# Layer-1 turned scores: the negated row maxima join through a selector matmul accumulated in PSUM, instead of rows sent by DMA into the query stack

A Trainium2 kernel in raw Bass, reviewed for correctness before it was run.

## The reference

~~~python
import numpy as np
import jax
import jax.numpy as jnp
def _softmax(x, axis=-1):
    return jax.nn.softmax(x, axis=axis)
def _gelu(x):
    return jax.nn.gelu(x, approximate=True)
def _silu(x):
    return jax.nn.silu(x)
def _sigmoid(x):
    return jax.nn.sigmoid(x)
def _layernorm(x, axis=-1, eps=1e-05):
    m = jnp.mean(x, axis=axis, keepdims=True)
    v = jnp.var(x, axis=axis, keepdims=True)
    return (x - m) / jnp.sqrt(v + eps)
def _scatter_add(tgt, idx, src, axis=0):
    return tgt.at[idx].add(src)
def _segment_sum(src, seg, n):
    return jax.ops.segment_sum(src, seg, n)
kernel_name = 'mk_xattn_ffn_d2_seqx_r8_9ae9b9'
def setup_inputs(seed: int=0):
    np.random.seed(seed)
    _w = jnp.asarray
    def _rec_inputs():
        import jax
        import jax.numpy as jnp
        _rk = jax.random.key(seed)
        x = -0.0002928 + 1 * jax.random.normal(jax.random.fold_in(_rk, 1), (8, 128, 128), jnp.float32)
        _lenS = 128 - jax.random.randint(jax.random.fold_in(_rk, 7), (8,), 0, max(1, 128 // 4) + 1, jnp.int32)
        _lenS2 = 128 - jax.random.randint(jax.random.fold_in(_rk, 8), (8,), 0, max(1, 128 // 4) + 1, jnp.int32)
        _ctx_1024P = jax.random.normal(jax.random.fold_in(_rk, 11), (8, 16, 128), jnp.float32)
        _ctx_1024c = jax.random.dirichlet(jax.random.fold_in(_rk, 511), 0.3 * jnp.ones((16,), jnp.float32), (8, 128))
        _ctx_1024t = jnp.einsum('bsk,bkd->bsd', _ctx_1024c, _ctx_1024P)
        _ctx_1024t = _ctx_1024t * jax.lax.rsqrt(jnp.mean(jnp.square(_ctx_1024t)) + 1e-12) * 0.953939
        ctx_1024 = -1.39393e-06 + 0.999914 * (_ctx_1024t + 0.3 * jax.random.normal(jax.random.fold_in(_rk, 611), (8, 128, 128), jnp.float32))
        _validS = jnp.arange(128)[None, :] < _lenS[:, None]
        _validS2 = jnp.arange(128)[None, :] < _lenS2[:, None]
        _causal = jnp.tril(jnp.ones((128, 128), dtype=bool))
        mask_1x1xSxS2_bk1 = jnp.broadcast_to(_validS2[0:1, None, None, :], (1, 1, 128, 128))
        return (x, ctx_1024, mask_1x1xSxS2_bk1)
    x, ctx_1024, mask_1x1xSxS2_bk1 = _rec_inputs()
    def _L0_xattn_setup():
        import jax, jax.numpy as jnp
        import numpy as np
        import math
        D_MODEL = 128
        NUM_HEADS = 16
        D_K = D_MODEL // NUM_HEADS
        SEQ = 512
        BATCH = 1
        NUM_BUCKETS = 32
        MAX_DISTANCE = 512
        def _relative_position_bucket(relative_position):
            n = jnp.maximum(-relative_position, 0)
            max_exact = NUM_BUCKETS // 2
            is_small = n < max_exact
            nf = jnp.maximum(n, 1).astype(jnp.float32)
            val_if_large = max_exact + (jnp.log(nf / max_exact) / math.log(MAX_DISTANCE / max_exact) * (NUM_BUCKETS - max_exact)).astype(jnp.int32)
            val_if_large = jnp.minimum(val_if_large, NUM_BUCKETS - 1)
            return jnp.where(is_small, n, val_if_large)
        key = jax.random.key(seed)
        ks = jax.random.split(key, 12)
        s = 1.0 / math.sqrt(D_MODEL)
        inp = {'query': jax.random.normal(ks[0], (BATCH, SEQ, D_MODEL), jnp.float32), 'key': jax.random.normal(ks[1], (BATCH, SEQ, D_MODEL), jnp.float32), 'value': jax.random.normal(ks[2], (BATCH, SEQ, D_MODEL), jnp.float32), 'mask': jnp.triu(jnp.ones((SEQ, SEQ), bool), k=1)[None, None], 'Wq': jax.random.normal(ks[3], (D_MODEL, D_MODEL), jnp.float32) * s, 'bq': jnp.zeros((D_MODEL,), jnp.float32), 'Wk': jax.random.normal(ks[4], (D_MODEL, D_MODEL), jnp.float32) * s, 'bk': jnp.zeros((D_MODEL,), jnp.float32), 'Wv': jax.random.normal(ks[5], (D_MODEL, D_MODEL), jnp.float32) * s, 'bv': jnp.zeros((D_MODEL,), jnp.float32), 'Wo': jax.random.normal(ks[6], (D_MODEL, D_MODEL), jnp.float32) * s, 'bo': jnp.zeros((D_MODEL,), jnp.float32), 'rpe_table': jax.random.normal(ks[7], (NUM_BUCKETS, NUM_HEADS), jnp.float32)}
        return inp
    _L0_xattn_all = _L0_xattn_setup()
    _L0_xattn_in = {k: v for k, v in _L0_xattn_all.items() if k in ('Wq', 'bq', 'Wk', 'bk', 'Wv', 'bv', 'Wo', 'bo', 'rpe_table')}
    del _L0_xattn_all
    def _L0_ffn_setup():
        import jax, jax.numpy as jnp
        import numpy as np
        D_MODEL, D_FF, RANK = (128, 512, 32)
        B, S = (4, 512)
        key = jax.random.key(seed)
        ks = jax.random.split(key, 7)
        return {'x': jax.random.normal(ks[0], (B, S, D_MODEL), dtype=jnp.float32), 'U1': jax.random.normal(ks[1], (D_MODEL, RANK), dtype=jnp.float32) * 0.02, 'V1': jax.random.normal(ks[2], (RANK, D_FF), dtype=jnp.float32) * 0.02, 'b1': jnp.zeros((D_FF,), dtype=jnp.float32), 'U2': jax.random.normal(ks[3], (D_FF, RANK), dtype=jnp.float32) * 0.02, 'V2': jax.random.normal(ks[4], (RANK, D_MODEL), dtype=jnp.float32) * 0.02, 'b2': jnp.zeros((D_MODEL,), dtype=jnp.float32)}
    _L0_ffn_all = _L0_ffn_setup()
    _L0_ffn_in = {k: v for k, v in _L0_ffn_all.items() if k in ('U1', 'V1', 'b1', 'U2', 'V2', 'b2')}
    del _L0_ffn_all
    def _L1_xattn_setup():
        import jax, jax.numpy as jnp
        import numpy as np
        N_HEAD = 16
        D_MODEL = 128
        D_K = D_MODEL // N_HEAD
        key = jax.random.key(seed)
        ks = jax.random.split(key, 11)
        B, S, D = (4, 256, D_MODEL)
        sc = 1.0 / np.sqrt(D)
        return {'Q': jax.random.normal(ks[0], (B, S, D), jnp.float32), 'K': jax.random.normal(ks[1], (B, S, D), jnp.float32), 'V': jax.random.normal(ks[2], (B, S, D), jnp.float32), 'Wq': jax.random.normal(ks[3], (N_HEAD, D, D_K), jnp.float32) * sc, 'bq': jnp.zeros((N_HEAD, D_K), jnp.float32), 'Wk': jax.random.normal(ks[4], (N_HEAD, D, D_K), jnp.float32) * sc, 'bk': jnp.zeros((N_HEAD, D_K), jnp.float32), 'Wv': jax.random.normal(ks[5], (N_HEAD, D, D_K), jnp.float32) * sc, 'bv': jnp.zeros((N_HEAD, D_K), jnp.float32), 'Wo': jax.random.normal(ks[6], (D, D), jnp.float32) * sc, 'bo': jnp.zeros((D,), jnp.float32)}
    _L1_xattn_all = _L1_xattn_setup()
    _L1_xattn_in = {k: v for k, v in _L1_xattn_all.items() if k in ('Wq', 'bq', 'Wk', 'bk', 'Wv', 'bv', 'Wo', 'bo')}
    del _L1_xattn_all
    def _L1_ffn_setup():
        import jax, jax.numpy as jnp
        import numpy as np
        B, L, D = (4, 128, 128)
        E, H, K = (16, 64, 8)
        EPS = 1e-12
        def _l2norm(v, axis=-1):
            n = jnp.sqrt(jnp.sum(v * v, axis=axis, keepdims=True))
            return v / jnp.maximum(n, EPS)
        if __name__ == '__main__':
            out = reference(**setup_inputs())
            print(out.shape)
        key = jax.random.key(seed)
        ks = jax.random.split(key, 8)
        s = lambda fan_in: 1.0 / np.sqrt(fan_in)
        return {'x': jax.random.normal(ks[0], (B, L, D), jnp.float32), 'gate_w': jax.random.normal(ks[1], (E, D), jnp.float32) * s(D), 'w_gate': jax.random.normal(ks[2], (E, D, H), jnp.float32) * s(D), 'w_up': jax.random.normal(ks[3], (E, D, H), jnp.float32) * s(D), 'w_down': jax.random.normal(ks[4], (E, H, D), jnp.float32) * s(H), 'sw_gate': jax.random.normal(ks[5], (D, H), jnp.float32) * s(D), 'sw_up': jax.random.normal(ks[6], (D, H), jnp.float32) * s(D), 'sw_down': jax.random.normal(ks[7], (H, D), jnp.float32) * s(H)}
    _L1_ffn_all = _L1_ffn_setup()
    _L1_ffn_in = {k: v for k, v in _L1_ffn_all.items() if k in ('gate_w', 'w_gate', 'w_up', 'w_down', 'sw_gate', 'sw_up', 'sw_down')}
    del _L1_ffn_all
    return {'x': x, 'ctx_1024': ctx_1024, 'mask_1x1xSxS2_bk1': mask_1x1xSxS2_bk1, 'L0_xattn_Wq': _L0_xattn_in['Wq'], 'L0_xattn_bq': _L0_xattn_in['bq'], 'L0_xattn_Wk': _L0_xattn_in['Wk'], 'L0_xattn_bk': _L0_xattn_in['bk'], 'L0_xattn_Wv': _L0_xattn_in['Wv'], 'L0_xattn_bv': _L0_xattn_in['bv'], 'L0_xattn_Wo': _L0_xattn_in['Wo'], 'L0_xattn_bo': _L0_xattn_in['bo'], 'L0_xattn_rpe_table': _L0_xattn_in['rpe_table'], 'L0_ffn_U1': _L0_ffn_in['U1'], 'L0_ffn_V1': _L0_ffn_in['V1'], 'L0_ffn_b1': _L0_ffn_in['b1'], 'L0_ffn_U2': _L0_ffn_in['U2'], 'L0_ffn_V2': _L0_ffn_in['V2'], 'L0_ffn_b2': _L0_ffn_in['b2'], 'L1_xattn_Wq': _L1_xattn_in['Wq'], 'L1_xattn_bq': _L1_xattn_in['bq'], 'L1_xattn_Wk': _L1_xattn_in['Wk'], 'L1_xattn_bk': _L1_xattn_in['bk'], 'L1_xattn_Wv': _L1_xattn_in['Wv'], 'L1_xattn_bv': _L1_xattn_in['bv'], 'L1_xattn_Wo': _L1_xattn_in['Wo'], 'L1_xattn_bo': _L1_xattn_in['bo'], 'L1_ffn_gate_w': _L1_ffn_in['gate_w'], 'L1_ffn_w_gate': _L1_ffn_in['w_gate'], 'L1_ffn_w_up': _L1_ffn_in['w_up'], 'L1_ffn_w_down': _L1_ffn_in['w_down'], 'L1_ffn_sw_gate': _L1_ffn_in['sw_gate'], 'L1_ffn_sw_up': _L1_ffn_in['sw_up'], 'L1_ffn_sw_down': _L1_ffn_in['sw_down']}
def reference(x, ctx_1024, mask_1x1xSxS2_bk1, L0_xattn_Wq, L0_xattn_bq, L0_xattn_Wk, L0_xattn_bk, L0_xattn_Wv, L0_xattn_bv, L0_xattn_Wo, L0_xattn_bo, L0_xattn_rpe_table, L0_ffn_U1, L0_ffn_V1, L0_ffn_b1, L0_ffn_U2, L0_ffn_V2, L0_ffn_b2, L1_xattn_Wq, L1_xattn_bq, L1_xattn_Wk, L1_xattn_bk, L1_xattn_Wv, L1_xattn_bv, L1_xattn_Wo, L1_xattn_bo, L1_ffn_gate_w, L1_ffn_w_gate, L1_ffn_w_up, L1_ffn_w_down, L1_ffn_sw_gate, L1_ffn_sw_up, L1_ffn_sw_down):
    import jax
    import jax.numpy as jnp
    def _L0_xattn_ref(query, key, value, mask, Wq, bq, Wk, bk, Wv, bv, Wo, bo, rpe_table):
        import jax, jax.numpy as jnp
        import numpy as np
        import math
        D_MODEL = 128
        NUM_HEADS = 16
        D_K = D_MODEL // NUM_HEADS
        SEQ = 512
        BATCH = 1
        NUM_BUCKETS = 32
        MAX_DISTANCE = 512
        def _relative_position_bucket(relative_position):
            n = jnp.maximum(-relative_position, 0)
            max_exact = NUM_BUCKETS // 2
            is_small = n < max_exact
            nf = jnp.maximum(n, 1).astype(jnp.float32)
            val_if_large = max_exact + (jnp.log(nf / max_exact) / math.log(MAX_DISTANCE / max_exact) * (NUM_BUCKETS - max_exact)).astype(jnp.int32)
            val_if_large = jnp.minimum(val_if_large, NUM_BUCKETS - 1)
            return jnp.where(is_small, n, val_if_large)
        B, S, _ = query.shape
        scale = jnp.sqrt(jnp.asarray(D_K, jnp.float32))
        def heads(x, W, b):
            return (x @ W + b).reshape(B, S, NUM_HEADS, D_K).transpose(0, 2, 1, 3)
        Q = heads(query, Wq, bq)
        K = heads(key, Wk, bk)
        V = heads(value, Wv, bv)
        energy = jnp.einsum('bhqd,bhkd->bhqk', Q, K) / scale
        pos = jnp.arange(S)
        rel = pos[None, :] - pos[:, None]
        bucket = _relative_position_bucket(rel)
        bias = rpe_table[bucket]
        energy = energy + bias.transpose(2, 0, 1)[None]
        neg = jnp.finfo(energy.dtype).min
        energy = jnp.where(mask, neg, energy)
        attn = jax.nn.softmax(energy, axis=-1)
        x = jnp.einsum('bhqk,bhkd->bhqd', attn, V)
        x = x.transpose(0, 2, 1, 3).reshape(B, S, D_MODEL)
        return x @ Wo + bo
    def _L0_ffn_ref(x, U1, V1, b1, U2, V2, b2):
        import jax, jax.numpy as jnp
        import numpy as np
        D_MODEL, D_FF, RANK = (128, 512, 32)
        B, S = (4, 512)
        P = jnp.einsum('bsd,dr->bsr', x, U1)
        H = jax.nn.gelu(jnp.einsum('bsr,rf->bsf', P, V1) + b1)
        Q = jnp.einsum('bsf,fr->bsr', H, U2)
        return jnp.einsum('bsr,rd->bsd', Q, V2) + b2
    def _L1_xattn_ref(Q, K, V, Wq, bq, Wk, bk, Wv, bv, Wo, bo):
        import jax, jax.numpy as jnp
        import numpy as np
        N_HEAD = 16
        D_MODEL = 128
        D_K = D_MODEL // N_HEAD
        q = jnp.einsum('bsd,hdk->bhsk', Q, Wq) + bq[None, :, None, :]
        k = jnp.einsum('bsd,hdk->bhsk', K, Wk) + bk[None, :, None, :]
        v = jnp.einsum('bsd,hdk->bhsk', V, Wv) + bv[None, :, None, :]
        scale = 1.0 / jnp.sqrt(jnp.asarray(q.shape[-1], q.dtype))
        scores = jnp.einsum('bhqk,bhsk->bhqs', q, k) * scale
        attn = jax.nn.softmax(scores, axis=-1)
        ctx = jnp.einsum('bhqs,bhsk->bhqk', attn, v)
        B, H, Sq, dk = ctx.shape
        concat = ctx.transpose(0, 2, 1, 3).reshape(B, Sq, H * dk)
        return concat @ Wo + bo
    def _L1_ffn_ref(x, gate_w, w_gate, w_up, w_down, sw_gate, sw_up, sw_down):
        import jax, jax.numpy as jnp
        import numpy as np
        B, L, D = (4, 128, 128)
        E, H, K = (16, 64, 8)
        EPS = 1e-12
        def _l2norm(v, axis=-1):
            n = jnp.sqrt(jnp.sum(v * v, axis=axis, keepdims=True))
            return v / jnp.maximum(n, EPS)
        if __name__ == '__main__':
            out = reference(**setup_inputs())
            print(out.shape)
        b, l, d = x.shape
        xf = x.reshape(-1, d)
        logits = _l2norm(xf) @ _l2norm(gate_w).T
        scores = jax.nn.sigmoid(logits)
        topk_scores, topk_idx = jax.lax.top_k(scores, K)
        topk_w = topk_scores / jnp.sum(topk_scores, axis=-1, keepdims=True)
        combine = jnp.sum(jax.nn.one_hot(topk_idx, E, dtype=xf.dtype) * topk_w[..., None], axis=1)
        g = jnp.einsum('nd,edh->neh', xf, w_gate)
        u = jnp.einsum('nd,edh->neh', xf, w_up)
        y = jnp.einsum('neh,ehd->ned', jax.nn.silu(g) * u, w_down)
        routed = jnp.einsum('ned,ne->nd', y, combine)
        shared = jax.nn.silu(xf @ sw_gate) * (xf @ sw_up) @ sw_down
        return (routed + shared).reshape(b, l, d)
    x = x + _L0_xattn_ref(_layernorm(x, axis=-1), ctx_1024, ctx_1024, mask_1x1xSxS2_bk1, L0_xattn_Wq, L0_xattn_bq, L0_xattn_Wk, L0_xattn_bk, L0_xattn_Wv, L0_xattn_bv, L0_xattn_Wo, L0_xattn_bo, L0_xattn_rpe_table)
    x = x + _L0_ffn_ref(_layernorm(x, axis=-1), L0_ffn_U1, L0_ffn_V1, L0_ffn_b1, L0_ffn_U2, L0_ffn_V2, L0_ffn_b2)
    x = x + _L1_xattn_ref(_layernorm(x, axis=-1), ctx_1024, ctx_1024, L1_xattn_Wq, L1_xattn_bq, L1_xattn_Wk, L1_xattn_bk, L1_xattn_Wv, L1_xattn_bv, L1_xattn_Wo, L1_xattn_bo)
    x = x + _L1_ffn_ref(_layernorm(x, axis=-1), L1_ffn_gate_w, L1_ffn_w_gate, L1_ffn_w_up, L1_ffn_w_down, L1_ffn_sw_gate, L1_ffn_sw_up, L1_ffn_sw_down)
    return x
_drawn_inputs = setup_inputs
def setup_inputs(seed=0):
    import zlib
    import numpy as np
    out = dict(_drawn_inputs(seed))
    spreads = {'L0_xattn_bq': (0.0, 0.1),
     'L0_xattn_bk': (0.0, 0.1),
     'L0_xattn_bv': (0.0, 0.1),
     'L0_xattn_bo': (0.0, 0.1),
     'L0_ffn_b1': (0.0, 0.8),
     'L0_ffn_b2': (0.0, 0.317),
     'L1_xattn_bq': (0.0, 1.432),
     'L1_xattn_bk': (0.0, 2.0),
     'L1_xattn_bv': (0.0, 0.346),
     'L1_xattn_bo': (0.0, 0.322)}
    factors = {'L0_ffn_U1': 8.0, 'L0_ffn_V1': 8.0, 'L0_ffn_U2': 7.982, 'L0_ffn_V2': 7.765}
    for name, (base, spread) in spreads.items():
        noise = np.random.default_rng([zlib.crc32(name.encode()), seed]).standard_normal(out[name].shape)
        drawn = base * np.exp(spread * noise) if base else spread * noise
        out[name] = jnp.asarray(drawn.astype(out[name].dtype))
    for name, factor in factors.items():
        out[name] = (out[name] * factor).astype(out[name].dtype)
    return out
~~~

## The kernel before

This version passed the check below.

Parts that the change does not touch are left out, as marked.

~~~python
from contextlib import ExitStack
import numpy as np
import concourse.bass as bass
from concourse import mybir
F32 = mybir.dt.float32
BF16 = mybir.dt.bfloat16
U8 = mybir.dt.uint8
ACT = mybir.ActivationFunctionType
ALU = mybir.AluOpType
AX = mybir.AxisListType
BATCH, SEQ, D = 8, 128, 128
HEADS, DK = 16, 8
HALF = HEADS // 2
PAIRS = BATCH // 2
TOK = 2 * SEQ
FF, RANK = 512, 32
FCH = FF // 128
EXPERTS, HID, TOPK = 16, 64, 8
ECH = EXPERTS * HID // 128
BUCKETS, MAX_DISTANCE = 32, 512
REL = 2 * SEQ - 1
MASKED = float(2 ** 100)
LN_EPS, L2_EPS = 1e-5, 1e-12
GELU_C, GELU_A = 0.7978845608028654, 0.044715
SCALE = float(DK) ** -0.5
Q_PART = (0, 0, 0, 1, 1, 2)
K_PART = (0, 1, 2, 0, 1, 0)
PRODS = len(Q_PART)
HROWS = PRODS * DK
SROWS = 2 * HROWS
MROWS = SROWS + 6
VW = 32
def bass_xattn_ffn_moe(nc, x_d, ctx_d, mask_d, wqk_d, wv_d, wo_d, bqk_d, bv_d, rows_d, table_d, u1t_d, v1_d, b1_d,
                       u2t_d, v2_d, gate_d, wg_d, wu_d, wd_d, swd_d, ident_d, onehot_d, expsel_d, out_d):
    rel_d = nc.dram_tensor("rel_bias_scratch", (HEADS, REL + 1), F32, kind="Internal").ap()
    with ExitStack() as ctx:
        def sb(name, shape, dt=F32):
            return ctx.enter_context(nc.sbuf_tensor(name, shape, dt))
        sems = {}
        def sem(name):
            if name not in sems:
                sems[name] = ctx.enter_context(nc.semaphore(name))
            return sems[name]
        def after(eng, name, p, n=None, of=1):
            n = of if n is None else n
            v = p * of + n
            if not (isinstance(v, int) and v <= 0):
                eng.wait_ge(sem(name), v)
        def before(eng, name, p, of=1):
            if not (isinstance(p, int) and p == 0):
                eng.wait_ge(sem(name), p * of)
        bank = [ctx.enter_context(nc.psum_tensor(f"bank{i}", [128, 512], F32)) for i in range(8)]
        Y_BANK = bank[7]
        FRONT = ["xcT", "k0", "k1", "q0", "v0", "v1"]
        LATE = (["xn3T", "logit", "combT", "shared", "C10", "C11", "nmT10", "nmT11", "o1"]
                + [f"{n}{c}" for n in ("gu", "cb") for c in range(ECH)]
                + [f"{n}1{b}{c}" for n in "ST" for b in range(2) for c in range(4)])
        BODY = {
# ... lines 59 to 63 left out
        BANKS = {"m": bank[4:7], "s": bank[0:2], "t": bank[2:4]}
        SETUP = {"m": ["xcT", "rel0", "k0", "k1", "q0", "v0", "v1", "w1", "w2", "gateT"], "s": [], "t": []}
        def uses(ring, turn):
            if isinstance(turn, str) and turn == "setup":
                return SETUP[ring]
            if isinstance(turn, str):
                return [u for u in BODY[ring] if u in LATE]
            skip = LATE if isinstance(turn, int) and turn == 0 else FRONT if isinstance(turn, int) and turn == PAIRS - 1 else []
            names = [u for u in BODY[ring] if u not in skip]
            if ring == "m" and isinstance(turn, int) and turn == 0:
                names.remove("C00")
                names.remove("C01")
                names[0:1] = ["C00", "xcT", "C01"]
            return names
        def number(ring, name, turn):
            k, body = len(BANKS[ring]), BODY[ring]
            assert len(body) % k == 0
            n = uses(ring, turn).index(name)
            if isinstance(turn, str) and turn == "setup":
                return n % k, n // k
            if isinstance(turn, int) and turn == 0:
                n += len(SETUP[ring])
                return n % k, n // k
            n += len(SETUP[ring]) + len(uses(ring, 0))
            if isinstance(turn, str):
                n += len(body) * (PAIRS - 2) + len(uses(ring, PAIRS - 1))
                return n % k, n // k
            return n % k, turn * (len(body) // k) + (n // k - len(body) // k)
        def fill(pe, ring, name, turn):
            k, n = number(ring, name, turn)
            if not (isinstance(n, int) and n == 0):
                pe.wait_ge(sem(f"{ring}_free{k}"), n)
            return BANKS[ring][k]
        def filled(ins, ring, name, turn):
            ins.then_inc(sem(f"{ring}_full{number(ring, name, turn)[0]}"), 1)
        def read(eng, ring, name, turn):
            k, n = number(ring, name, turn)
            eng.wait_ge(sem(f"{ring}_full{k}"), n + 1)
            return BANKS[ring][k]
        def free(ins, ring, name, turn):
            ins.then_inc(sem(f"{ring}_free{number(ring, name, turn)[0]}"), 1)
        def freed(eng, ring, name, turn):
            k, n = number(ring, name, turn)
            eng.wait_ge(sem(f"{ring}_free{k}"), n + 1)
# ... lines 108 to 113 left out
        rowb = sb("rowb", [128, 3, 2, D])
        table = sb("table", [BUCKETS, HEADS])
        onehot = sb("onehot", [BUCKETS, REL + 1])
        u1t = sb("u1t", [RANK, D])
# ... lines 118 to 135 left out
        maskn = sb("maskn", [SEQ, SEQ])
        relrow = sb("relrow", [HEADS, REL + 1])
        biasq = sb("biasq", [SEQ, HALF, 2, SEQ])
        half = sb("half", [128, 4])
        x0 = sb("x0", [128, 2, D])
# ... lines 141 to 143 left out
        xout = sb("xout", [128, 2, D])
        xn = [sb(f"xn{n}", [128, 2, D]) for n in range(4)]
        xnT = [sb(f"xnT{n}", [128, TOK]) for n in range(4)]
        xcT = sb("xcT_sb", [128, 2, TOK])
        stats = sb("stats", [128, 4, 2, 6])
        mv = sb("mv", [128, 4, 2, 2])
        ve = sb("ve", [128, 4, 2])
        rstd = sb("rstd", [128, 4, 2])
        dummy = sb("tiny", [128, 4])
        qf = sb("qf", [128, 2, TOK])
        qr = sb("qr", [128, 2, TOK])
        qsp = sb("qsp", [128, 3, 2, TOK], BF16)
        kf = sb("kf", [128, 2, TOK])
        kr = sb("kr", [128, 2, TOK])
        ksp = sb("ksp", [128, 3, 2, TOK], BF16)
        qst = [sb("qst0", [SROWS, HALF, 2, TOK], BF16), sb("qst1", [MROWS, HALF, TOK], BF16)]
        kst = [sb("kst0", [SROWS, HALF, TOK], BF16), sb("kst1", [MROWS, HALF, 2, TOK], BF16)]
        STACK_DMAS = {"qst0": 2 * PRODS, "kst0": PRODS, "qst1": PRODS, "kst1": 2 * PRODS}
        ones = sb("ones", [3, HALF, TOK], BF16)
        vf = sb("vf", [128, 2 * TOK])
        va = sb("va", [128, 2, 2, HEADS, VW])
        es = sb("es", [128, 2, HEADS, SEQ])
        mx = sb("mx", [128, 2, 2, HEADS])
        mr = sb("mr", [128, 2, HEADS])
        nmw = sb("nm", [128, 2, 128], BF16)
        nm = nmw[:, :, 0:3 * HEADS].rearrange("p b (hh n hp) -> p b n hp hh", hh=2, n=3)
        nmT = sb("nmT_sb", [3 * HEADS, 2, SEQ], BF16)
        pt = sb("pt", [128, 2, 2, HEADS, SEQ])
        ct1 = sb("ct1", [128, 2, 4, 4, 32])
        crc = sb("crc", [128, 2, 4, 4])
        ct2 = sb("ct2", [128, 2, 4, 4, DK])
        ct3 = sb("ct3", [128, 2, 2, SEQ])
        fv = sb("fv", [128, FCH, TOK])
        fs = sb("fs", [128, FCH, TOK])
# ... lines 178 to 206 left out
        def _(sp):
            def stack(to, name, parts, l, n, part):
                r = 2 * DK * n
                if STACK_DMAS[f"{name}{l}"] == PRODS:
                    sp.dma_start(to[l][r:r + 2 * DK, :, :], parts[:, part, l, :]).then_inc(sem(f"{name}{l}_in"), 16)
                else:
                    for hh in range(2):
                        sp.dma_start(to[l][r + DK * hh:r + DK * hh + DK, :, hh, :],
                                     parts[64 * hh:64 * hh + 64, part, l, :]).then_inc(sem(f"{name}{l}_in"), 16)
            def stack_q(l, p, turn):
                for n, part in enumerate(Q_PART):
                    if n == Q_PART.index(part):
                        if part == 0:
                            freed(sp, "m", f"q{l}", turn)
                        else:
                            after(sp, f"q_{('mid', 'split')[part - 1]}{l}", p)
                    stack(qst, "qst", qsp, l, n, part)
            def stack_k(l, p, turn):
                for part in range(3):
                    if l == 0 or isinstance(turn, str):
                        if l == 1:
                            after(sp, "k_split1", p)
                        elif part == 0:
                            freed(sp, "m", "k0", turn)
                        else:
                            after(sp, f"k_{('mid', 'split')[part - 1]}0", p)
                    for n in range(PRODS):
                        if K_PART[n] == part:
                            stack(kst, "kst", ksp, l, n, part)
            def max_rows(b, turn):
                freed(sp, "m", f"nmT1{b}", turn)
                sp.dma_start(qst[1][SROWS:MROWS, :, b * SEQ:(b + 1) * SEQ],
                             nmT[:, b, :]).then_inc(sem(f"max1{b}_in"), 16)
            load_pair(sp, 0)
            sp.dma_start(ident[:], ident_d).then_inc(sem("ident_in"), 16)
            sp.dma_start(wqk[:], wqk_d).then_inc(sem("wqk_in"), 16)
            sp.dma_start(bqk[:], bqk_d).then_inc(sem("bqk_in"), 16)
            sp.dma_start(table[:], table_d).then_inc(sem("rel_in"), 16)
            sp.dma_start(onehot[:], onehot_d).then_inc(sem("rel_in"), 16)
            sp.dma_start(wv[:], wv_d).then_inc(sem("wv_in"), 16)
            sp.dma_start(mask8[:], mask_d).then_inc(sem("mask_in"), 16)
            sp.dma_start(gate[:], gate_d).then_inc(sem("gate_in"), 16)
            sp.dma_start(bvb[:], bv_d.partition_broadcast(128)).then_inc(sem("bias_in"), 16)
            sp.dma_start(rowb[:], rows_d.partition_broadcast(128)).then_inc(sem("bias_in"), 16)
            sp.dma_start(u1t[:], u1t_d).then_inc(sem("ffw_in"), 16)
            sp.dma_start(v1[:], v1_d).then_inc(sem("ffw_in"), 16)
            freed(sp, "m", "rel0", "setup")
            sp.dma_start(rel_d, relrow[:]).then_inc(sem("stored"), 16)
            sp.dma_start(u2t[:], u2t_d).then_inc(sem("ffw_in"), 16)
            sp.dma_start(v2[:], v2_d).then_inc(sem("ffw_in"), 16)
            sp.dma_start(b1[:], b1_d).then_inc(sem("b1_in"), 16)
            sp.wait_ge(sem("stored"), 16)
            for hh in range(2):
                src = bass.AP(tensor=rel_d.tensor, offset=HALF * hh * (REL + 1),
                              ap=[[1, SEQ], [REL + 1, HALF], [1, SEQ]])
                sp.dma_start(biasq[:, :, hh, :], src).then_inc(sem("biasq_in"), 16)
            stack_k(0, 0, "setup")
            sp.wait_ge(sem("stacks_cleared"), 2)
            stack_q(0, 0, "setup")
            after(sp, "res0", 0)
            load_pair(sp, 1)
            sp.wait_ge(sem("ones"), 1)
            for hh in range(2):
                r = SROWS + 3 * hh
                sp.dma_start(kst[1][r:r + 3, :, hh, :], ones[:]).then_inc(sem("kst_ones"), 16)
            after(sp, "k_split1", 0)
            def store(p, first):
                after(sp, "xout", p, of=2)
                sp.dma_start(out_d[bass.ds(first, 2)].rearrange("b s d -> s b d"), xout[:]).then_inc(sem("stored"), 16)
            def body(i):
                first = isinstance(i, int) and i == 0
                last = isinstance(i, int) and i == PAIRS - 1
                out_row = 2 * (i - 1) if isinstance(i, int) else sp.snap(2 * i - 2)
                if first:
                    sp.dma_start(wo[:], wo_d).then_inc(sem("wo_in"), 16)
                    sp.dma_start(expself[:], expsel_d).then_inc(sem("expsel_in"), 16)
                    sp.dma_start(wg[:], wg_d).then_inc(sem("moe_in"), 16)
                    sp.dma_start(wu[:], wu_d).then_inc(sem("moe_in"), 16)
                    sp.dma_start(wd[:], wd_d).then_inc(sem("moe_in"), 16)
                    sp.dma_start(swd[:], swd_d).then_inc(sem("moe_in"), 16)
                if not first:
                    max_rows(0, i)
                    max_rows(1, i)
                    read(sp, "t", "T113", i)
                else:
                    read(sp, "s", "S013", i)
                stack_k(1, i, i)
                if not last:
                    stack_k(0, i + 1, i)
                    stack_q(0, i + 1, i)
                stack_q(1, i, i)
                if not first:
                    store(i - 1, out_row)
            body(0)
            with sp.Fori(1, PAIRS - 1) as i:
                body(i)
            body(PAIRS - 1)
            max_rows(0, "tail")
            max_rows(1, "tail")
            store(PAIRS - 1, 2 * (PAIRS - 1))
            sp.wait_ge(sem("stored"), 16 * (PAIRS + 1))
        @block.gpsimd
        def _(pool):
            def power(n, p):
                after(pool, f"ve{n}", p)
                pool.tensor_tensor(rstd[:, n, :], ve[:, n, :], half[:, 0:2], ALU.pow).then_inc(sem(f"rstd{n}"), 1)
            def residual(n, src):
                pool.tensor_tensor(res[n][:], src[:], rowb[:, n], ALU.add).then_inc(sem(f"res{n}"), 1)
            def rest_q(l, p, turn):
                freed(pool, "m", f"q{l}", turn)
                pool.tensor_tensor(qr[:, l], qf[:, l], qsp[:, 0, l], ALU.subtract).then_inc(sem(f"q_rest{l}"), 1)
            def last_q(l, p):
                after(pool, f"q_mid{l}", p)
                pool.tensor_tensor(qsp[:, 2, l], qr[:, l], qsp[:, 1, l], ALU.subtract).then_inc(sem(f"q_split{l}"), 1)
            def rest_k(l, p, turn):
                if l == 0:
                    freed(pool, "m", "k0", turn)
                else:
                    after(pool, "k_top1", p)
# ... lines 326 to 329 left out
            def add_value_bias(l, p, turn):
                if l == 0:
                    freed(pool, "m", "v1", turn)
                elif not (isinstance(turn, int) and turn == 0):
                    read(pool, "m", "C11", turn)
# ... lines 335 to 358 left out
            pool.wait_ge(sem("bias_in"), 32)
            after(pool, "x0_in", 0, of=16)
            residual(0, x0)
            pool.wait_ge(sem("va_cleared"), 1)
# ... lines 363 to 592 left out
        def _(dve):
# ... lines 594 to 666 left out
            def add_ffn(i):
                src = read(dve, "m", "ffy", i)
                after(dve, "res1", i)
                free(dve.tensor_tensor(xs[2][:], src[:, 0:TOK].rearrange("p (b d) -> p b d", b=2), res[1][:],
                                       ALU.add), "m", "ffy", i)
                freed(dve, "m", "ffy", i)
            def router_clamp(p):
                after(dve, "ss", p, of=2)
                dve.tensor_scalar(sc[:], ss[:], L2_EPS * L2_EPS, None, ALU.max).then_inc(sem("ss_clamped"), 1)
            def router_best(p, turn):
# ... lines 677 to 681 left out
                free(ins, "m", "logit", turn)
                freed(dve, "m", "logit", turn)
                dve.tensor_copy(dummy[:, 2:3], half[:, 0:1]).then_inc(sem("wait_carried"), 1)
                for b in range(2):
                    dve.max(top[:, b], lg[:, b]).then_inc(sem("top"), 1)
                after(dve, "top", p, of=2)
                dve.tensor_copy(dummy[:, 3:4], half[:, 0:1]).then_inc(sem("wait_carried"), 1)
                for b in range(2):
                    dve.match_replace(lr[:, b], top[:, b], lg[:, b], -1e30).then_inc(sem("lr"), 1)
                after(dve, "lr", p, of=2)
                dve.tensor_tensor(sel[:], lr[:], lg[:], ALU.not_equal).then_inc(sem("sel"), 1)
            def router_weights(p):
# ... lines 694 to 701 left out
                for b in range(2):
                    dve.tensor_scalar(comb[:, b], sw[:, b], swr[:, b:b + 1], 0.5, ALU.mult, ALU.mult)\
                       .then_inc(sem("comb"), 1)
                after(dve, "comb", p, of=2)
                dve.tensor_copy(csp[:, :, 0], comb[:]).then_inc(sem("csp"), 1)
                after(dve, "csp", p, 1, 3)
# ... lines 708 to 728 left out
            def weighted(c, p, turn):
                freed(dve, "s", f"gu{c}", turn)
                if c >= 2:
                    after(dve, "down", p, c - 1, ECH + 1)
                src = read(dve, "t", f"cb{c}", turn)
                free(dve.tensor_tensor(hT[:, c % 2], gb[:, c % 4], src[:, 0:TOK], ALU.mult), "t", f"cb{c}", turn)
            def output(p):
                dve.wait_ge(sem("stored"), 16 * (p + 1))
                after(dve, "down", p, of=ECH + 1)
                for b in range(2):
                    dve.tensor_tensor(xout[:, b], Y_BANK[:, b * D:(b + 1) * D], xs[3][:, b], ALU.add)\
                       .then_inc(sem("xout"), 1)
            dve.memset(nmw[:], 0.0).then_inc(sem("pads"), 1)
            dve.memset(cspw[:], 0.0).then_inc(sem("pads"), 1)
            dve.wait_ge(sem("half"), 1)
            after(dve, "x0_in", 0, of=16)
            variance(0, x0, 0)
            normalize(0, x0, 0)
            dve.memset(qst[0][:], 0.0).then_inc(sem("stacks_cleared"), 1)
            src = read(dve, "m", "rel0", "setup")
            free(dve.tensor_scalar(relrow[:], src[0:HEADS, 0:REL + 1], -1.0, None, ALU.mult), "m", "rel0", "setup")
            dve.wait_ge(sem("mask_in"), 16)
            dve.tensor_scalar(maskn[:], mask8[:], MASKED, None, ALU.mult).then_inc(sem("maskn"), 1)
            dve.memset(kst[1][:], 0.0).then_inc(sem("stacks_cleared"), 1)
            dve.memset(ones[:], 1.0).then_inc(sem("ones"), 1)
            dve.wait_ge(sem("maskn"), 1)
            dve.wait_ge(sem("biasq_in"), 32)
            v = biasq[:].rearrange("p a b k -> p (a b) k")
            dve.tensor_tensor(v, v, maskn[:].unsqueeze(1).broadcast_to([SEQ, HEADS, SEQ]), ALU.add)\
               .then_inc(sem("masked"), 1)
            dve.memset(va[:], 0.0).then_inc(sem("va_zeros"), 1)
            dve.wait_ge(sem("va_zeros"), 1)
            dve.memset(va[:, :, :, :, DK:DK + 1], 1.0).then_inc(sem("va_cleared"), 1)
            dve.wait_ge(sem("ident_in"), 16)
            dve.tensor_copy(identb[:], ident[:]).then_inc(sem("identb"), 1)
            dve.wait_ge(sem("gsq"), 1)
            dve.tensor_scalar(gss[:, 0:1], gss[:, 0:1], L2_EPS * L2_EPS, None, ALU.max).then_inc(sem("gss"), 1)
            dve.wait_ge(sem("gate_norm"), 1)
            dve.tensor_scalar(gsq[:], gate[:], gss[:, 1:2], None, ALU.mult).then_inc(sem("gate_normed"), 1)
            free(dve.tensor_copy(w1[:], read(dve, "m", "w1", "setup")[:]), "m", "w1", "setup")
# ... lines 769 to 773 left out
            def body(i):
# ... lines 775 to 778 left out
                if not last:
                    after(dve, "x0_in", i + 1, of=16)
                    variance(0, x0, i + 1)
                    normalize(0, x0, i + 1)
# ... lines 783 to 846 left out
        def _(pe):
            def turn_tokens(n, name, i, turn):
                after(pe, f"xn{n}", i, of=2)
                dst = fill(pe, "m", name, turn)
                for b in range(2):
                    ins = pe.transpose(dst[:, b * SEQ:(b + 1) * SEQ], xn[n][:, b], ident[:])
                filled(ins, "m", name, turn)
            def turn_front(p, turn):
                after(pe, "xn0", p, of=2)
                after(pe, "cx_in", p, of=16)
                dst = fill(pe, "m", "xcT", turn)
                for k, src in enumerate((xn[0], cx)):
# ... lines 859 to 862 left out
            def keys(l, turn):
                freed(pe, "m", "xcT", turn)
                dst = fill(pe, "m", f"k{l}", turn)
                filled(pe.matmul(dst[:, 0:TOK], wqk[:, l, 1], xcT[:, 1], start=True, stop=True), "m", f"k{l}", turn)
            def queries(l, turn):
                freed(pe, "m", "xn2T" if l else "xcT", turn)
                dst = fill(pe, "m", f"q{l}", turn)
                ins = pe.matmul(dst[:, 0:TOK], wqk[:, l, 0], xnT[2][:] if l else xcT[:, 0], start=True, stop=True)
                filled(ins, "m", f"q{l}", turn)
            def value_rows(b, turn):
                dst = fill(pe, "m", f"v{b}", turn)
                filled(pe.matmul(dst[:, 0:TOK], xcT[:, 1, b * SEQ:(b + 1) * SEQ], wv[:], start=True, stop=True),
                       "m", f"v{b}", turn)
            def scores(l, b, cs, p, turn):
                if b == 0 and 0 in cs:
                    for name in (f"kst{l}", f"qst{l}"):
                        after(pe, f"{name}_in", p, of=16 * STACK_DMAS[name])
                for c in cs:
                    dst = fill(pe, "s", f"S{l}{b}{c}", turn)
                    tok = slice(b * SEQ, (b + 1) * SEQ)
                    for hp in (2 * c, 2 * c + 1):
                        at = 2 * (hp - 2 * c) * SEQ
                        if l == 1:
                            ins = pe.matmul(dst[:, at:at + 2 * SEQ].rearrange("p (h k) -> p h k", h=2),
                                            qst[1][0:SROWS, hp, tok], kst[1][0:SROWS, hp, :, tok],
                                            start=True, stop=True)
                        else:
                            for hh in range(2):
                                ins = pe.matmul(dst[:, at + hh * SEQ:at + (hh + 1) * SEQ],
                                                qst[0][:, hp, hh, tok], kst[0][:, hp, tok], start=True, stop=True)
                    filled(ins, "s", f"S{l}{b}{c}", turn)
            def turn_max(b, p, turn):
                after(pe, f"nm1{b}", p)
                dst = fill(pe, "m", f"nmT1{b}", turn)
                ins = pe.transpose(dst[:].bitcast(BF16)[:, 0:SEQ], nmw[:, b], identb[:])
                filled(ins, "m", f"nmT1{b}", turn)
            def turn_weights0(b, cs, i):
                for c in cs:
                    after(pe, f"p0{b}", i, c + 1, 4)
                    dst = fill(pe, "t", f"T0{b}{c}", i)
                    for s in range(4):
                        ins = pe.transpose(dst[:, s * SEQ:(s + 1) * SEQ], es[:, b, 4 * c + s], ident[:])
                    filled(ins, "t", f"T0{b}{c}", i)
            def scores1_turned(b, p, turn):
                after(pe, f"max1{b}_in", p, of=16)
                for c in range(4):
                    dst = fill(pe, "t", f"T1{b}{c}", turn)
                    tok = slice(b * SEQ, (b + 1) * SEQ)
                    for s in range(4):
                        hp, hh = 2 * c + s // 2, s % 2
                        ins = pe.matmul(dst[:, s * SEQ:(s + 1) * SEQ], kst[1][:, hp, hh, tok],
                                        qst[1][:, hp, tok], start=True, stop=True)
                    filled(ins, "t", f"T1{b}{c}", turn)
            def values(l, b, p, turn):
                if b == 0:
                    after(pe, f"va{l}", p)
                dst = fill(pe, "m", f"C{l}{b}", turn)
                for c in range(4):
                    freed(pe, "t", f"T{l}{b}{c}", turn)
                    for s in range(4 * c, 4 * c + 4):
                        head = HALF * (s % 2) + s // 2
                        j, g = head // 4, head % 4
                        ins = pe.matmul(dst[32 * j:32 * j + VW, g * SEQ:(g + 1) * SEQ], va[:, l, b, head],
                                        pt[:, l, b, s], start=True, stop=True)
                filled(ins, "m", f"C{l}{b}", turn)
            def attention_out(l, p, turn):
                after(pe, f"ct3{l}", p, of=2)
                dst = fill(pe, "m", f"o{l}", turn)
                for b in range(2):
                    ins = pe.matmul(dst[:, b * D:(b + 1) * D], ct3[:, l, b], wo[:, l], start=True, stop=True)
                filled(ins, "m", f"o{l}", turn)
            def ffn_up(n, i):
                if n == 0:
                    freed(pe, "m", "xn1T", i)
                dst = fill(pe, "m", f"ff{n}", i)
                for k in range(2):
                    f = 2 * n + k
                    ins = pe.matmul(dst[:, k * TOK:(k + 1) * TOK], w1[:, f * 128:(f + 1) * 128], xnT[1][:],
                                    start=True, stop=True)
                filled(ins, "m", f"ff{n}", i)
            def ffn_down(i):
                dst = fill(pe, "m", "ffy", i)
                for f in range(FCH):
                    if f % 2 == 0:
                        after(pe, "fh", i, f // 2 + 1, 2)
                    for b in range(2):
                        ins = pe.matmul(dst[:, b * D:(b + 1) * D], fh[:, f, b * SEQ:(b + 1) * SEQ], w2[:, f],
                                        start=(f == 0 and b == 0), stop=(f == FCH - 1), skip_group_check=True)
                filled(ins, "m", "ffy", i)
            def logits(turn):
                freed(pe, "m", "xn3T", turn)
                dst = fill(pe, "m", "logit", turn)
                for b in range(2):
                    ins = pe.matmul(dst[:, b * EXPERTS:(b + 1) * EXPERTS], xnT[3][:, b * SEQ:(b + 1) * SEQ], gateT[:],
                                    start=True, stop=True)
                filled(ins, "m", "logit", turn)
            def gate_up(c, turn):
# ... lines 960 to 962 left out
                for k, w in enumerate((wg, wu)):
                    ins = pe.matmul(dst[0:rows, k * TOK:(k + 1) * TOK], w[:, c * 128:c * 128 + rows], xnT[3][:],
                                    start=True, stop=True)
                filled(ins, ring, name, turn)
            def turn_weights(p, turn):
                after(pe, "csp", p, of=3)
                dst = fill(pe, "m", "combT", turn)
                for b in range(2):
                    ins = pe.transpose(dst[:].bitcast(BF16)[:, b * SEQ:(b + 1) * SEQ], cspw[:, b], identb[:])
                filled(ins, "m", "combT", turn)
            def spread(c, turn):
                dst = fill(pe, "t", f"cb{c}", turn)
                filled(pe.matmul(dst[:, 0:TOK], expsel[:, c], combT[:], start=True, stop=True), "t", f"cb{c}", turn)
            def down(c, p, turn):
                rows = 128 if c < ECH else HID
                freed(pe, *(("t", f"cb{c}") if c < ECH else ("m", "shared")), turn)
                for b in range(2):
                    ins = pe.matmul(Y_BANK[:, b * D:(b + 1) * D], hT[0:rows, c % 2, b * SEQ:(b + 1) * SEQ],
                                    wd[:, c] if c < ECH else swd[:], start=(c == 0 and b == 0), stop=(c == ECH),
                                    skip_group_check=True)
                ins.then_inc(sem("down"), 1)
            pe.wait_ge(sem("ident_in"), 16)
            turn_front(0, "setup")
            pe.wait_ge(sem("rel_in"), 32)
            dst = fill(pe, "m", "rel0", "setup")
            ins = pe.matmul(dst[0:HEADS, 0:REL + 1], table[:], onehot[:], start=True, stop=True)
            filled(ins, "m", "rel0", "setup")
            pe.wait_ge(sem("wqk_in"), 16)
# ... lines 991 to 997 left out
            dst = fill(pe, "m", "w1", "setup")
            filled(pe.matmul(dst[:], u1t[:], v1[:], start=True, stop=True), "m", "w1", "setup")
            dst = fill(pe, "m", "w2", "setup")
            for n in range(FCH):
                ins = pe.matmul(dst[:, n * D:(n + 1) * D], u2t[:, n * 128:(n + 1) * 128], v2[:], start=True, stop=True)
            filled(ins, "m", "w2", "setup")
            pe.wait_ge(sem("gate_normed"), 1)
# ... lines 1005 to 1007 left out
            def body(i):
# ... lines 1009 to 1069 left out
                if not first:
                    turn_weights(p, i)
                    gate_up(2, i)
                    freed(pe, "m", "combT", i)
                    spread(0, i)
                    spread(1, i)
# ... lines 1076 to 1085 left out
                    spread(4, i)
                turn_tokens(2, "xn2T", i, i)
                if not first:
                    down(3, p, i)
                    spread(5, i)
                queries(1, i)
                if not first:
                    for c in range(6, ECH):
                        gate_up(c, i)
                        down(c - 2, p, i)
                        spread(c, i)
                    gate_up(ECH, i)
                    for c in range(ECH - 2, ECH + 1):
                        down(c, p, i)
            body(0)
            pe.wait_ge(sem("kst_ones"), 32)
            pe.wait_ge(sem("moe_in"), 64)
            pe.wait_ge(sem("expsel"), 1)
            with pe.Fori(1, PAIRS - 1) as i:
                body(i)
            body(PAIRS - 1)
            p = PAIRS - 1
            scores(1, 0, range(4), p, "tail")
            scores(1, 1, (0, 1), p, "tail")
            turn_max(0, p, "tail")
            scores(1, 1, (2, 3), p, "tail")
            scores1_turned(0, p, "tail")
            turn_max(1, p, "tail")
            values(1, 0, p, "tail")
            scores1_turned(1, p, "tail")
            values(1, 1, p, "tail")
# ... lines 1117 to 1122 left out
            gate_up(2, "tail")
            freed(pe, "m", "combT", "tail")
            spread(0, "tail")
            spread(1, "tail")
# ... lines 1127 to 1133 left out
def bucket_onehot():
    behind = np.maximum(np.arange(REL) - (SEQ - 1), 0)
    exact = BUCKETS // 2
    f = np.maximum(behind, 1).astype(np.float32)
    large = exact + (np.log(f / np.float32(exact)) / np.float32(np.log(MAX_DISTANCE / exact))
                     * np.float32(BUCKETS - exact)).astype(np.int32)
    bucket = np.where(behind < exact, behind, np.minimum(large, BUCKETS - 1))
    out = np.zeros((BUCKETS, REL + 1), np.float32)
    out[bucket, np.arange(REL)] = 1.0
    return out
def expert_selector():
    out = np.zeros((3, EXPERTS, ECH, 128), np.float32)
    for e in range(EXPERTS):
        first = e * HID
        out[:, e, first // 128, first % 128:first % 128 + HID] = 1.0
    return out.reshape(3 * EXPERTS, ECH, 128)
def kernel(**inputs):
    import numpy as _np
    import concourse.bacc as _bacc
    from concourse import mybir as _mybir
    from concourse.bass_utils import run_bass_kernel_spmd as _run
    a = {k: _np.asarray(v) for k, v in inputs.items()}
    heads_in = lambda w: w.transpose(1, 0, 2).reshape(D, D)
    wq1, wk1, wv1 = (heads_in(a[f"L1_xattn_W{c}"]) for c in "qkv")
    by_dim = lambda w: w.reshape(-1, 2, HALF, DK).swapaxes(2, 3).reshape(w.shape)
    experts_in = lambda w: w.transpose(1, 0, 2).reshape(D, EXPERTS * HID)
    arrays = {
        "x": a["x"],
        "ctx": a["ctx_1024"][:, ::-1],
        "mask": a["mask_1x1xSxS2_bk1"].reshape(SEQ, SEQ)[:, ::-1].view(_np.uint8),
        "wqk": _np.stack([_np.stack([by_dim(a["L0_xattn_Wq"]), by_dim(a["L0_xattn_Wk"])], 1),
                          _np.stack([by_dim(wq1), by_dim(wk1)], 1)], 1),
        "wv": _np.stack([a["L0_xattn_Wv"], wv1], 1),
        "wo": _np.stack([a["L0_xattn_Wo"], a["L1_xattn_Wo"]], 1),
        "bqk": _np.stack([by_dim(a[f"L{l}_xattn_b{c}"].reshape(D)) for l in range(2) for c in "qk"], 1),
        "bv": _np.tile(_np.concatenate([a["L0_xattn_bv"], a["L1_xattn_bv"].reshape(D)]), (2, 1)),
        "rows": _np.stack([_np.tile(a[n], (2, 1)) for n in ("L0_xattn_bo", "L0_ffn_b2", "L1_xattn_bo")]),
        "table": a["L0_xattn_rpe_table"],
        "u1t": a["L0_ffn_U1"].T,
        "v1": a["L0_ffn_V1"],
        "b1": a["L0_ffn_b1"].reshape(FCH, 128).T,
        "u2t": a["L0_ffn_U2"].T,
        "v2": a["L0_ffn_V2"],
        "gate": a["L1_ffn_gate_w"],
        "wg": _np.concatenate([experts_in(a["L1_ffn_w_gate"]), a["L1_ffn_sw_gate"]], 1),
        "wu": _np.concatenate([experts_in(a["L1_ffn_w_up"]), a["L1_ffn_sw_up"]], 1),
        "wd": a["L1_ffn_w_down"].reshape(ECH, 128, D).transpose(1, 0, 2),
        "swd": a["L1_ffn_sw_down"],
        "ident": _np.eye(128, dtype=_np.float32),
        "onehot": bucket_onehot(),
        "expsel": expert_selector(),
    }
    arrays = {f"in_{k}": _np.ascontiguousarray(v) for k, v in arrays.items()}
    nc = _bacc.Bacc("TRN2", target_bir_lowering=False, num_devices=1)
    args = [nc.dram_tensor(k, v.shape, _mybir.dt.from_np(v.dtype), kind="ExternalInput").ap() for k, v in arrays.items()]
    args.append(nc.dram_tensor("out_0", (BATCH, SEQ, D), _mybir.dt.float32, kind="ExternalOutput").ap())
    bass_xattn_ffn_moe(nc, *args)
    r = _run(nc, [arrays], core_ids=[0])
    return r.results[0]["out_0"]
~~~

## The change

The turned layer-1 scores need the negated row maximum added to every column before the exponential. Until now the transposed maxima travelled by DMA into six extra rows of `qst[1]`, against rows of ones in `kst[1]`. The new version keeps them in `nmT` and adds them with a second bf16 matmul per head, against a constant 0/1 selector `maxsel` that picks the three split rows of that head. This takes a DMA round trip out of the path between the maxima and the turned scores, and drops `ones`, the extra stack rows and their semaphores.

~~~diff
--- before.py
+++ after.py
@@ -4,8 +4,9 @@
 from concourse import mybir
 F32 = mybir.dt.float32
 BF16 = mybir.dt.bfloat16
 U8 = mybir.dt.uint8
+U16 = mybir.dt.uint16
 ACT = mybir.ActivationFunctionType
 ALU = mybir.AluOpType
 AX = mybir.AxisListType
 BATCH, SEQ, D = 8, 128, 128
@@ -27,12 +28,11 @@
 K_PART = (0, 1, 2, 0, 1, 0)
 PRODS = len(Q_PART)
 HROWS = PRODS * DK
 SROWS = 2 * HROWS
-MROWS = SROWS + 6
 VW = 32
 def bass_xattn_ffn_moe(nc, x_d, ctx_d, mask_d, wqk_d, wv_d, wo_d, bqk_d, bv_d, rows_d, table_d, u1t_d, v1_d, b1_d,
-                       u2t_d, v2_d, gate_d, wg_d, wu_d, wd_d, swd_d, ident_d, onehot_d, expsel_d, out_d):
+                       u2t_d, v2_d, gate_d, wg_d, wu_d, wd_d, swd_d, ident_d, onehot_d, expsel_d, maxsel_d, out_d):
     rel_d = nc.dram_tensor("rel_bias_scratch", (HEADS, REL + 1), F32, kind="Internal").ap()
     with ExitStack() as ctx:
         def sb(name, shape, dt=F32):
             return ctx.enter_context(nc.sbuf_tensor(name, shape, dt))
@@ -155,12 +155,12 @@
         qsp = sb("qsp", [128, 3, 2, TOK], BF16)
         kf = sb("kf", [128, 2, TOK])
         kr = sb("kr", [128, 2, TOK])
         ksp = sb("ksp", [128, 3, 2, TOK], BF16)
-        qst = [sb("qst0", [SROWS, HALF, 2, TOK], BF16), sb("qst1", [MROWS, HALF, TOK], BF16)]
-        kst = [sb("kst0", [SROWS, HALF, TOK], BF16), sb("kst1", [MROWS, HALF, 2, TOK], BF16)]
+        qst = [sb("qst0", [SROWS, HALF, 2, TOK], BF16), sb("qst1", [SROWS, HALF, TOK], BF16)]
+        kst = [sb("kst0", [SROWS, HALF, TOK], BF16), sb("kst1", [SROWS, HALF, 2, TOK], BF16)]
         STACK_DMAS = {"qst0": 2 * PRODS, "kst0": PRODS, "qst1": PRODS, "kst1": 2 * PRODS}
-        ones = sb("ones", [3, HALF, TOK], BF16)
+        maxsel = sb("maxsel", [3 * HEADS, HEADS, SEQ], U16)
         vf = sb("vf", [128, 2 * TOK])
         va = sb("va", [128, 2, 2, HEADS, VW])
         es = sb("es", [128, 2, HEADS, SEQ])
         mx = sb("mx", [128, 2, 2, HEADS])
@@ -232,12 +232,8 @@
                             after(sp, f"k_{('mid', 'split')[part - 1]}0", p)
                     for n in range(PRODS):
                         if K_PART[n] == part:
                             stack(kst, "kst", ksp, l, n, part)
-            def max_rows(b, turn):
-                freed(sp, "m", f"nmT1{b}", turn)
-                sp.dma_start(qst[1][SROWS:MROWS, :, b * SEQ:(b + 1) * SEQ],
-                             nmT[:, b, :]).then_inc(sem(f"max1{b}_in"), 16)
             load_pair(sp, 0)
             sp.dma_start(ident[:], ident_d).then_inc(sem("ident_in"), 16)
             sp.dma_start(wqk[:], wqk_d).then_inc(sem("wqk_in"), 16)
             sp.dma_start(bqk[:], bqk_d).then_inc(sem("bqk_in"), 16)
@@ -264,12 +260,9 @@
             sp.wait_ge(sem("stacks_cleared"), 2)
             stack_q(0, 0, "setup")
             after(sp, "res0", 0)
             load_pair(sp, 1)
-            sp.wait_ge(sem("ones"), 1)
-            for hh in range(2):
-                r = SROWS + 3 * hh
-                sp.dma_start(kst[1][r:r + 3, :, hh, :], ones[:]).then_inc(sem("kst_ones"), 16)
+            sp.dma_start(maxsel[:], maxsel_d).then_inc(sem("maxsel_in"), 16)
             after(sp, "k_split1", 0)
             def store(p, first):
                 after(sp, "xout", p, of=2)
                 sp.dma_start(out_d[bass.ds(first, 2)].rearrange("b s d -> s b d"), xout[:]).then_inc(sem("stored"), 16)
@@ -284,10 +277,8 @@
                     sp.dma_start(wu[:], wu_d).then_inc(sem("moe_in"), 16)
                     sp.dma_start(wd[:], wd_d).then_inc(sem("moe_in"), 16)
                     sp.dma_start(swd[:], swd_d).then_inc(sem("moe_in"), 16)
                 if not first:
-                    max_rows(0, i)
-                    max_rows(1, i)
                     read(sp, "t", "T113", i)
                 else:
                     read(sp, "s", "S013", i)
                 stack_k(1, i, i)
@@ -300,10 +291,8 @@
             body(0)
             with sp.Fori(1, PAIRS - 1) as i:
                 body(i)
             body(PAIRS - 1)
-            max_rows(0, "tail")
-            max_rows(1, "tail")
             store(PAIRS - 1, 2 * (PAIRS - 1))
             sp.wait_ge(sem("stored"), 16 * (PAIRS + 1))
         @block.gpsimd
         def _(pool):
@@ -749,9 +738,8 @@
             free(dve.tensor_scalar(relrow[:], src[0:HEADS, 0:REL + 1], -1.0, None, ALU.mult), "m", "rel0", "setup")
             dve.wait_ge(sem("mask_in"), 16)
             dve.tensor_scalar(maskn[:], mask8[:], MASKED, None, ALU.mult).then_inc(sem("maskn"), 1)
             dve.memset(kst[1][:], 0.0).then_inc(sem("stacks_cleared"), 1)
-            dve.memset(ones[:], 1.0).then_inc(sem("ones"), 1)
             dve.wait_ge(sem("maskn"), 1)
             dve.wait_ge(sem("biasq_in"), 32)
             v = biasq[:].rearrange("p a b k -> p (a b) k")
             dve.tensor_tensor(v, v, maskn[:].unsqueeze(1).broadcast_to([SEQ, HEADS, SEQ]), ALU.add)\
@@ -903,16 +891,19 @@
                     for s in range(4):
                         ins = pe.transpose(dst[:, s * SEQ:(s + 1) * SEQ], es[:, b, 4 * c + s], ident[:])
                     filled(ins, "t", f"T0{b}{c}", i)
             def scores1_turned(b, p, turn):
-                after(pe, f"max1{b}_in", p, of=16)
+                freed(pe, "m", f"nmT1{b}", turn)
                 for c in range(4):
                     dst = fill(pe, "t", f"T1{b}{c}", turn)
                     tok = slice(b * SEQ, (b + 1) * SEQ)
                     for s in range(4):
                         hp, hh = 2 * c + s // 2, s % 2
-                        ins = pe.matmul(dst[:, s * SEQ:(s + 1) * SEQ], kst[1][:, hp, hh, tok],
-                                        qst[1][:, hp, tok], start=True, stop=True)
+                        pe.matmul(dst[:, s * SEQ:(s + 1) * SEQ], kst[1][:, hp, hh, tok], qst[1][:, hp, tok],
+                                  start=(s == 0), stop=False, skip_group_check=True)
+                    for s in range(4):
+                        ins = pe.matmul(dst[:, s * SEQ:(s + 1) * SEQ], maxsel[:, 4 * c + s].bitcast(BF16), nmT[:, b],
+                                        start=False, stop=True, skip_group_check=True)
                     filled(ins, "t", f"T1{b}{c}", turn)
             def values(l, b, p, turn):
                 if b == 0:
                     after(pe, f"va{l}", p)
@@ -1097,9 +1088,9 @@
                     gate_up(ECH, i)
                     for c in range(ECH - 2, ECH + 1):
                         down(c, p, i)
             body(0)
-            pe.wait_ge(sem("kst_ones"), 32)
+            pe.wait_ge(sem("maxsel_in"), 16)
             pe.wait_ge(sem("moe_in"), 64)
             pe.wait_ge(sem("expsel"), 1)
             with pe.Fori(1, PAIRS - 1) as i:
                 body(i)
@@ -1146,8 +1137,14 @@
     for e in range(EXPERTS):
         first = e * HID
         out[:, e, first // 128, first % 128:first % 128 + HID] = 1.0
     return out.reshape(3 * EXPERTS, ECH, 128)
+def max_selector():
+    out = np.zeros((2, 3, HALF, HALF, 2, SEQ), np.uint16)
+    for hp in range(HALF):
+        for hh in range(2):
+            out[hh, :, hp, hp, hh] = 0x3F80
+    return out.reshape(3 * HEADS, HEADS, SEQ)
 def kernel(**inputs):
     import numpy as _np
     import concourse.bacc as _bacc
     from concourse import mybir as _mybir
@@ -1181,8 +1178,9 @@
         "swd": a["L1_ffn_sw_down"],
         "ident": _np.eye(128, dtype=_np.float32),
         "onehot": bucket_onehot(),
         "expsel": expert_selector(),
+        "maxsel": max_selector(),
     }
     arrays = {f"in_{k}": _np.ascontiguousarray(v) for k, v in arrays.items()}
     nc = _bacc.Bacc("TRN2", target_bir_lowering=False, num_devices=1)
     args = [nc.dram_tensor(k, v.shape, _mybir.dt.from_np(v.dtype), kind="ExternalInput").ap() for k, v in arrays.items()]
~~~

## The check

The check is the build for the chip, then a run in the instruction-level simulator with its race detector on. The run must end, and the outputs must be finite and agree with the reference within bounds. The ways it can end:

A. it passes
B. a data race: two accesses to the same memory (SBUF, PSUM or DRAM) that nothing orders, a PSUM bank conflict among them
C. a semaphore race: a wait that different increments can meet, or an increment or clear that is not ordered with a wait and can change what the wait sees
D. deadlock or hang: instructions wait on each other for ever, whether the build finds the cycle, the simulator stops, or the run times out
E. NaN or inf turns up in an output or on the way
F. wrong values: finite, but they differ from the reference by more than the check allows
G. a read of memory that was never written or still holds another tile's data, or an access out of bounds
H. the build refuses the kernel: no space, an operand or instruction that the hardware rules do not allow, or a check of the builder such as low-precision accumulation
I. the chip stops the program with an error

## The review, before the run

**Accumulation in the T1 banks.** This is the part with the most new behaviour. Four score matmuls write columns `s*SEQ` of one bank, with `start=(s == 0), stop=False`. The first one covers all 128 partitions and clears the written bits of the whole 2 KiB bank, as the Trainium skill's PSUM page describes. Heads s=1..3 therefore find clear bits and overwrite whatever an earlier fill left there. Their bits are then set, so the four `start=False` selector matmuls add. `ffn_down` already uses this form: its `b == 1` matmul at `f == 0` runs with `start=False` and `skip_group_check=True`. Only the last selector matmul carries `filled`, so no reader sees the bank early.

**Selector layout.** `nm` is laid out `(hh n hp)`, so row `hh*24 + n*8 + hp` of `nmT` belongs to head (hp, hh). `max_selector` sets `out[hh, :, hp, hp, hh]`, which is the same three rows, in head column `2*hp + hh`. In `scores1_turned`, hp = 2c + s//2 and hh = s%2, so 2*hp + hh = 4c + s, which is the index used. 0x3F80 is 1.0 in bf16. The product `maxsel[:, 4c+s].T @ nmT[:, b]` is [128 keys, 128 queries] with the maximum constant over keys, as before.

**nmT, read after write.** The old SP code waited `freed(sp, "m", f"nmT1{b}", turn)` and then read `nmT` by DMA. PE now makes the same wait before its first use. The old wait on `max1{b}_in` came strictly after that point, so the new one cannot close a cycle.

**nmT, write after read.** T1b3 signals its bank full, its reader frees it, and PE waits for that in `values`. Only later does PE issue the next pair's `turn_max`, whose full count the writer of `nmT` needs. The next write is ordered behind the selector reads.

**Stack reuse.** SP still waits `read(sp, "t", "T113", i)` before it rewrites `kst[1]` and `qst[1]`. That count now fires after the selector matmuls, which follow the last stack read. `sp.wait_ge(sem("stacks_cleared"), 2)` still covers the memset of `kst[1]`, so losing the `ones` wait costs no ordering.

**Counts.** `maxsel_in` receives one increment of 16, and PE waits for 16 after `body(0)`, before any T1 use. All visible incrementers and waiters of `max1*_in`, `ones` and `kst_ones` are gone. A forgotten waiter in an omitted part would hang, but none is visible.

**Least trusted place: an ordering that came indirectly through SP.** SP used to pass `store(i-2)`, which waits on `xout`, before issuing `max_rows(0, i)`. PE therefore learned that `output(i-2)` had read `Y_BANK` before `down(0)` overwrote it. That route is gone. One remaining route is `freed(pe, "t", "cb0")`, signalled by the DVE's `weighted(0)`, which should follow the previous pair's `output` in the DVE's in-order stream. The call order in the DVE body is not shown. `weighted(0)` must itself follow the wait on all nine `down` counts before `hT[:, 0]` can be reused, which fits that order. The other knowledge SP carried still reaches PE through `kst1_in` and `qst1_in`.

**Shapes and space.** `maxsel` takes 16*128*2 = 4096 bytes per partition, exactly what `ones` took (8*256*2). The operands are 48-partition bf16 with matching K, a size `spread` already uses. The same-width bitcast is legal, and `maxsel_d` stands in the same position in the signature and in `arrays`.

**Uninitialised reads.** All 96 rows of both stacks are written as before, and all 48 rows of `nmT` were already read by the old DMA.

**Numerics.** The three bf16 parts of the maximum still add up in fp32. The only difference is one extra fp32 rounding of the score before the subtraction.

Chances: A 0.90, B 0.035, C 0.01, D 0.015, E 0.005, F 0.015, G 0.005, H 0.01, I 0.005.

Forecast: A

## The result

The version passed the check. It also gave the right result on a Trainium2 chip.

## Which parts matter

Each of these was run through the same check:

- the change without its part at lines 907 to 914 (from `after(pe, f"max1{b}_in", p, of=16)`) of the kernel before: deadlocked ("DeadlockException: Deadlock detected! / simulate(): machine quiescent with 17 timeline(s) still parked — deadlock: /   core 0 I-1212: parked on SemWait { wait: SyncWait { sync_type: semaphore, id: 181, ant_name: Some("s_full0"), wait_mode: sem_ge_reg, wait_value: None, wait_reg: Some("DVE_tmp_1107") }, receive_overhead_ns: 7 }")

## Why

The change passed, and it also gave the right result on a chip. The riskiest places hold for these reasons.

**Producer and consumer moved together.** The change deletes `max_rows` from SP, which held the printed increments of `max1{b}_in`. It also changes the head of `scores1_turned` to `freed(pe, "m", f"nmT1{b}", turn)`.

The run with the `scores1_turned` part left out shows what a half-made move does. PE kept `after(pe, f"max1{b}_in", p, of=16)`, whose smallest target is 16, on a semaphore that no printed line increments any more. That run deadlocked.

The quoted wait is not this one. It is on `s_full0`, with its value in `DVE_tmp_1107`, so it is a VectorE wait for an s-ring fill. PE makes those fills, in `scores` and in `gate_up`.

In the printed tail order, `scores1_turned(0, p, "tail")` comes before `gate_up(2, "tail")`; the loop body's order is partly left out. The fitting reading is that PE parked in `scores1_turned` and VectorE then starved for a fill that PE issues later. The tool text quotes no PE wait, so this chain is inferred.

**Accumulation inside one bank.** Four heads share a T1 bank. `start=(s == 0)` is true for s=0 alone. That matmul writes 128 output partitions, so it clears the written bits of the whole 2 KiB bank. Heads 1 to 3 find clear bits and overwrite, and the selector matmuls find set bits and add.

Had the old `start=True` stayed on all four score matmuls, each start would have cleared the bits of the heads before it. The selectors for s = 0, 1 and 2 would then overwrite scores with the negated maximum alone, giving wrong values (not run).

**One signal per bank.** `filled(ins, ...)` takes the last selector matmul. Taking the last score matmul instead would let the reader in before the maxima are added (not run).

**Index agreement.** `nm` is ordered `(hh n hp)`, so row hh·24 + n·8 + hp of `nmT` belongs to head (hp, hh). `max_selector` sets `out[hh, :, hp, hp, hh]`, which is those three rows in head column 2·hp + hh. With hp = 2c + s//2 and hh = s%2 that column is 4c + s, the index in `maxsel[:, 4 * c + s]`. Ordering the head column as 8·hh + hp instead would subtract another head's maximum for most heads (not run).

**`nmT` in time.** The read uses the same `freed` wait that guarded the old DMA. The next write of `nmT[:, b]` needs the next pair's `turn_max`, which PE issues after the selector matmuls.

**Stacks and constant.** SP rewrites the layer-1 stacks after `read(sp, "t", "T113", i)`, and that count now follows the selector matmuls, hence all stack reads. `maxsel_in` gets one increment of 16, and PE waits for 16 after `body(0)`, before the loop.

**What is not settled.** SP's old DMA also carried knowledge of `xout` to PE, which bore on reuse of `Y_BANK`. The race detector accepted the version, so some order remains. The review's route through `freed(pe, "t", "cb0")` is plausible, but the VectorE body that would confirm it is partly left out.

## On a chip

The simulator models the written bits, and the Trainium skill's PSUM page reports that on silicon they act per 32-partition quadrant and column. Each matmul into a T1 bank writes all 128 partitions, so the two views agree here, and the chip's right result fits that. Nothing shown repeats the run on the chip, and no timing is given, so any speed gain is unmeasured.

## The review in hindsight

The forecast was right. The deciding step was the bank trace: s=0 clears the whole bank, "Heads s=1..3 therefore find clear bits and overwrite", and the selectors then add. With the row and column arithmetic for `maxsel`, that answered the main wrong-value risks from the printed code.

The count check was also to the point. It stated that all visible increments and waits of `max1*_in` had gone and that "A forgotten waiter in an omitted part would hang". The run with the `scores1_turned` part left out restored one such waiter, and it deadlocked.

Its least trusted place, the `Y_BANK` order that had come through SP, was a fair suspicion. The review left it open because the call order in the VectorE body could not be checked. The pass shows that some order exists, without confirming the named route. No real flaw stands out.

## What to carry to other kernels

When a hand-over is removed, search for every increment and every wait of its semaphore and move both sides together; a wait left behind whose count no remaining increment can reach never ends, and the reported wait may sit on another engine. When a second matmul is to add into a bank shared by several column groups that are open at once, let only the first matmul issued there carry `start`, because a later start clears the bits of the whole bank in the quadrants it writes. Check that this first matmul writes every 32-partition quadrant that the later ones write, and that the groups use disjoint columns. Check also what other ordering the removed path carried by the way.
